# A change to a kernel

A Trainium2 kernel in raw Bass. Each change is traced through the code before it is run; then its result is given, and at the end why.

## The inputs

From the reference program:

~~~python
kernel_name = 'mk_conv_attn_hybrid_d4_conv_nchw128_r4_25f6aa'
~~~

The reference program's inputs, by name, type and shape:

~~~text
x: float32 [16, 32, 16, 16]
L0_conv_w_theta: float32 [4, 32]
L0_conv_w_phi: float32 [4, 32]
L0_conv_w_g: float32 [16, 32]
L0_conv_w_o: float32 [32, 16]
L0_conv_gamma: float32 [1]
L1_conv_gamma: float32 [32]
L1_conv_beta: float32 [32]
L1_conv_W_in: float32 [128, 32]
L1_conv_conv_w: float32 [64, 1, 4]
L1_conv_conv_b: float32 [64]
L1_conv_W_x: float32 [34, 64]
L1_conv_W_dt: float32 [64, 2]
L1_conv_b_dt: float32 [64]
L1_conv_A_log: float32 [64, 16]
L1_conv_D_skip: float32 [64]
L1_conv_W_out: float32 [32, 64]
L1_conv_W_p: float32 [32, 32]
L1_conv_b_p: float32 [32]
L1_conv_s1: float32 [1]
L1_conv_s2: float32 [1]
L2_attn_Wq: float32 [256, 32]
L2_attn_Wk: float32 [256, 32]
L2_attn_Wv: float32 [256, 32]
L2_attn_Wu: float32 [32, 256]
L2_attn_bu: float32 [32]
L2_ffn_router_w: float32 [32, 8]
L2_ffn_router_b: float32 [8]
L2_ffn_expert_w: float32 [8, 32, 32]
L2_ffn_expert_b: float32 [8, 32]
L3_attn_edge_index: int32 [2, 1048576]
L3_attn_edge_values: float32 [1048576]
L3_attn_positions: float32 [65536, 3]
L3_attn_qkv_w: float32 [32, 96]
L3_attn_qkv_b: float32 [96]
L3_attn_proj_w: float32 [32, 32]
L3_attn_proj_b: float32 [32]
L3_attn_gate_w: float32 [4, 1]
L3_attn_gate_b: float32 [4]
L3_ffn_ffn_w1: float32 [33, 19, 32, 128]
L3_ffn_ffn_b1: float32 [33, 19, 128]
L3_ffn_ffn_w2: float32 [33, 19, 128, 32]
L3_ffn_ffn_b2: float32 [33, 19, 32]
L3_ffn_wq: float32 [33, 19, 32, 32]
L3_ffn_wk: float32 [33, 19, 32, 32]
L3_ffn_wv: float32 [33, 19, 32, 32]
L3_ffn_wo: float32 [33, 19, 32, 32]
L3_ffn_attn_mask: bool [33, 19]
L3_ffn_ffn_mask: bool [33, 19]
~~~

## The kernel

This version passes the check below. Parts that the changes do not touch are left out, as marked.

~~~python
from contextlib import ExitStack
from itertools import islice
import concourse.bass as bass
from concourse import mybir
ALU = mybir.AluOpType
ACT = mybir.ActivationFunctionType
F32 = mybir.dt.float32
BF16 = mybir.dt.bfloat16
I32 = mybir.dt.int32
U32 = mybir.dt.uint32
U8 = mybir.dt.uint8
AX_X = mybir.AxisListType.X
AX_XY = mybir.AxisListType.XY
P = 128
C = 32
G = P // C
J = 4
N = 256
NT = J * N
HALF = 512
# ... lines 21 to 23 left out
def hybrid_kernel(nc, a, out):
    with ExitStack() as ctx:
        def sb(name, shape, dt=F32):
            return ctx.enter_context(nc.sbuf_tensor(name, shape, dt))
        def sem(name):
            return ctx.enter_context(nc.semaphore(name))
        ps = ctx.enter_context(nc.psum_tensor("ps", [P, 8, HALF], F32))
        def bank(k, n=1):
            return ps[:, k:k + n, :].rearrange("p a b -> p (a b)")
# ... lines 33 to 73 left out
        parts = late[0:BC, 0:J * HALF].bitcast(BF16)
# ... lines 75 to 77 left out
        work = sb("work", [P, 23 * NT])
        def area(at, n):
            return work[:, at * NT:(at + n) * NT]
# ... lines 81 to 104 left out
        x2 = sb("x2", [P, J, N + TAPS - 1])
        dA = sb("dA", [P, 2, NT])
        dBu = sb("dBu", [P, 2, NT])
        hst = sb("hst", [P, 2, NT])
        h_buf = [hst[:, 0, :], hst[:, 1, :], area(22, 1)]
        hC = sb("hC", [P, 2, NT])
        b_sb = sb("b_sb", [P, 2, NT])
        b_buf = [b_sb[:, 0, :], b_sb[:, 1, :], dA[:, 0, :], dA[:, 1, :]]
        b_rows = area(0, 1)
        b_dram = nc.dram_tensor("b_rows_all", [J, 2 * S, NT], F32, kind="Internal").ap()
        bn6 = sb("bn6", [P, J, 6])
        bn2 = sb("bn2", [P, J, 2])
        rs4 = sb("rs4", [P, J])
        H2 = 8
        WT = N // C
        wq2 = sb("wq2", [C, H2, C])
        wk2 = sb("wk2", [C, H2, C])
        wv2 = sb("wv2", [C, H2, C])
        wu_nat = sb("wu_nat", [C, H2 * C])
        wu_t = sb("wu_t", [C, H2 * C])
        w_km = sb("w_km", [P, H2, P])
        w_vu = sb("w_vu", [P, H2 * C])
        b_u = sb("b_u", [P, 1])
        band = sb("band", [P, 3, C])
        older, upto, after = band[:, 0, :], band[:, 1, :], band[:, 2, :]
# ... lines 130 to 144 stand in the diff
        rb_row = sb("rb_row", [1, G, E2])
        eb_bd = x2[0:G * E2, 0, 0:P]
        gate_t = area(13, 1)[0:G * E2, :]
        rank = sb("rank", [P, E2])
        TT = 2 * J
        lg = area(16, 1)[:, 0 * N:1 * N].rearrange("p (t e) -> p t e", e=E2)
        sel_a = area(16, 1)[:, 1 * N:2 * N].rearrange("p (t e) -> p t e", e=E2)
        sel_b = area(16, 1)[:, 2 * N:3 * N].rearrange("p (t e) -> p t e", e=E2)
        gate = area(16, 1)[:, 3 * N:4 * N].rearrange("p (t e) -> p t e", e=E2)
        top1 = sb("top1", [P, TT * G])
        top2 = sb("top2", [P, TT * G])
        mix = [area(14 + k, 1) for k in range(2)]
        EDGES = a["L3_attn_edge_values"].shape[0]
        EF = EDGES // P
        NCH = 4
        EC = EF // NCH
        SEG = 256
        SLOTS = 48
        CELLS = N * C
        CHUNK = 16
        GW = CHUNK
        SYMBOL = 6
        SPACE = SYMBOL + 1
        PLANES = 4
        flat2 = lambda t: t[:, :, :].rearrange("p a b -> p (a b)")
        e_row = [area(9 + 4 * k, 2).bitcast(I32) for k in range(3)] + [flat2(dA).bitcast(I32)]
        e_col = [area(11 + 4 * k, 2).bitcast(I32) for k in range(3)] + [flat2(dBu).bitcast(I32)]
# ... lines 172 to 174 left out
        k_a = hC[:, 1, SEG:2 * SEG].bitcast(I32)
        k_b = hC[:, 1, 2 * SEG:3 * SEG].bitcast(I32)
        k_key = hC[:, 1, 3 * SEG:4 * SEG].bitcast(I32)
        seg_bits = b_sb[:, 1, 0:SEG].bitcast(I32)
        top48 = b_sb[:, 1, SEG:SEG + SLOTS]
        d_a = b_sb[:, 1, 320:320 + SLOTS].bitcast(I32)
        d_b = b_sb[:, 1, 384:384 + SLOTS].bitcast(I32)
        d_c = b_sb[:, 1, 448:448 + SLOTS].bitcast(I32)
        d_row = b_sb[:, 1, 512:512 + SLOTS].bitcast(I32)
        d_col = b_sb[:, 1, 576:576 + SLOTS].bitcast(I32)
# ... lines 185 to 189 left out
        weight = sb("weight", [P, 1], I32)
        p_base = sb("p_base", [P, 2], I32)
# ... lines 192 to 198 left out
        inv_i = hC[:, 1, 0:G * 2 * C].rearrange("p (g c) -> p g c", g=G).bitcast(I32)
        symbols = hC[:, 1, G * 2 * C:G * 2 * C * PLANES].rearrange("p (g k c) -> p g k c", g=G, c=2 * C)
        g_row = dBu[:, 0, 0:GW].bitcast(I32)
        g_col = dBu[:, 1, 0:GW].bitcast(I32)
        g_x = hC[:, 0, SLOTS * C // 2:SLOTS * C // 2 + GW].bitcast(I32)
        g_u = hC[:, 0, SLOTS * C // 2 + GW:SLOTS * C // 2 + 2 * GW]
        over = sb("over", [P, 2])
        over_i = sb("over_i", [1, 1], I32)
# ... lines 207 to 229 left out
        added = work[:, 0:BL * G * KN].rearrange("p (b g k) -> p b g k", g=G, k=KN)
        k3 = work[:, 6 * NT:6 * NT + J * BL * G * KN].rearrange("p (s g k) -> p s g k", g=G, k=KN)
# ... lines 232 to 234 left out
        s3 = [work[:, (14 + 2 * k) * NT:(14 + 2 * k) * NT + G * BL * KN] for k in range(2)]
# ... lines 236 to 250 left out
        p4 = area(8, 1)[:, 0:HALF]
        pt4 = area(9, 1)[:, 0:HALF]
        y4 = area(10, 1)
        w4 = area(11, 1)[:, 0:4 * C].rearrange("p (k c) -> p k c", c=C)
        w1_4 = area(11, 1)[:, HALF:HALF + F]
        w2_4 = area(11, 1)[:, HALF + F:HALF + F + C]
        b1_4 = area(11, 1)[:, HALF + F + C:HALF + F + C + 1]
        b2_4 = area(11, 1)[:, HALF + F + C + 8:HALF + F + C + 9]
# ... lines 259 to 278 left out
        ctrl = sb("ctrl", [1, 1], I32)
# ... lines 280 to 343 left out
        qm_sb = sem("qm_sb")
        s2_ps = sem("s2_ps")
        v2_ps = sem("v2_ps")
        s2_read = sem("s2_read")
        v2_sb = sem("v2_sb")
# ... lines 349 to 354 left out
        o2_ps = sem("o2_ps")
# ... lines 356 to 475 left out
                    a["L2_ffn_expert_w"].rearrange("e d c -> d e c")
                yield eb_bd[E2 * g:E2 * g + E2, C * g:C * g + C], a["L2_ffn_expert_b"]
        n_ex = 16 * len(list(load_experts()))
        def load_w3():
            col = lambda v: v.rearrange("(c o) -> c o", o=1)
            qkv, qkv_b = a["L3_attn_qkv_w"], a["L3_attn_qkv_b"]
            hd = C // H3
            for g in range(G):
                r = slice(C * g, C * g + C)
                yield w_q3[r, r], qkv[:, 0:C]
                yield w_k3[r, r], qkv[:, C:2 * C]
                yield w_p3[r, r], a["L3_attn_proj_w"]
                yield b_q3[r, :], col(qkv_b)[0:C, :]
                yield b_k3[r, :], col(qkv_b)[C:2 * C, :]
                yield b_p3[r, :], col(a["L3_attn_proj_b"])
                for h in range(H3):
                    c = slice(2 * C + hd * h, 2 * C + hd * h + hd)
                    yield w_v3[r, h, hd * h:hd * h + hd], qkv[:, c]
                h, c = g, slice(2 * C + hd * g, 2 * C + hd * g + hd)
                yield b_v3[C * h + hd * h:C * h + hd * h + hd, :], col(qkv_b)[c, :]
                yield gate_w3[r, :], broadcast_rows(a["L3_attn_gate_w"][h, :], C)
                yield gate_b3[r, :], broadcast_rows(a["L3_attn_gate_b"][h:h + 1], C)
        n_w3 = 16 * len(list(load_w3()))
        n_w2 = 16 * len(list(load_w2()))
# ... lines 500 to 506 stand in the diff
            return dst, src if copies == 1 else broadcast_rows(src, copies)
        def load_attention_step(at):
            for k, name in enumerate(("wq", "wk", "wv", "wo")):
                yield step_weight(w4[:, k, :], name, at)
        def step_vector(name, at, copies):
            src = a["L3_ffn_" + name].rearrange("b o x -> (b o) x")[bass.ds(at, 1), :].rearrange("o x -> x o")
            return src if copies == 1 else broadcast_rows(src, copies)
        N_STEP = 16 * 4
        def step_flags(eng, active):
            code = eng.snap(active, min_val=0, max_val=4 * STEPS + 3)
            return code, code & 1, (code >> 1) & 1
        ATTN_PE = 3 + 3 * B
        ATTN_ACT = 3 + B
        ATTN_DVE = 2 + 3 * B
        FFN_PE = G + 1
        FFN_ACT = 3
        FIND, AFTER = 5, 3
        LINKS = 2 + FIND + AFTER
        FFN_DVE = 2
        def hold(eng, s_, value):
            eng.wait_ge(s_, value)
            eng.sem_inc(loop_passed, 1)
        def chained(eng, chain):
            count = [0]
# ... lines 531 to 535 left out
        def weigh_planes(eng, k, q):
            r = slice(CHUNK * q, CHUNK * (q + 1))
            return eng.tensor_tensor(plane_hot[k],
                                     col_hot[:, r, :].unsqueeze(2).to_broadcast([P, CHUNK, PLANES, C]),
                                     weighed[:, r, :].unsqueeze(3).to_broadcast([P, CHUNK, PLANES, C]),
                                     ALU.mult)
        def half(h):
            return slice(h * HALF, (h + 1) * HALF)
# ... lines 544 to 632 left out
        def _(pool):
# ... lines 634 to 636 left out
            nc.gpsimd.memset(zero_bf[:, :], 0.0)
            nc.gpsimd.memset(idle_bf[:, :], 0.0).then_inc(filled, 1)
# ... lines 639 to 651 left out
            link(nc.gpsimd.iota(ops_at[:, :].bitcast(I32), pattern=[[1, NOPS]], base=0, channel_multiplier=0))
# ... lines 653 to 703 left out
            nc.gpsimd.tensor_copy(pick_state[:, :, :, :],
                                  diag[0:BC, :].rearrange("p (v n) -> p n v", v=2).unsqueeze(3)
                                  .to_broadcast([BC, S, 2, 64])).then_inc(w_rows_sb, 1)
            pool.wait_ge(w1_dve, 1)
            for v, w in ((0, w_in1), (1, w_in2)):
                last = nc.gpsimd.tensor_tensor(w_taps[:, v, :, :],
                                               w[:, 0:64].unsqueeze(1).to_broadcast([P, TAPS, 64]),
# ... lines 711 to 717 left out
            for h in range(G):
                r = slice(C * h, C * h + C)
                link(nc.gpsimd.affine_select(out=older[r, :], in_=older[r, :], compare_op=ALU.is_gt,
                                             fill=0.0, base=0, pattern=[[1, C]], channel_multiplier=-1))
                link(nc.gpsimd.affine_select(out=upto[r, :], in_=upto[r, :], compare_op=ALU.is_ge,
                                             fill=0.0, base=0, pattern=[[1, C]], channel_multiplier=-1))
                link(nc.gpsimd.affine_select(out=after[r, :], in_=after[r, :], compare_op=ALU.is_gt,
# ... lines 725 to 769 left out
                if i >= 1:
                    gather(i - 1)
            gather(J * S - 1)
            assert J * S == 2 * C
            pool.wait_ge(x_new, 2 * 2)
            nc.gpsimd.memset(xpad[:, :, 0:C], 0.0).then_inc(filled, 1)
            nc.gpsimd.memset(eb_bd, 0.0)
            nc.gpsimd.memset(e_bd, 0.0).then_inc(filled, 1)
            pool.wait_ge(over_sb, 1)
            more = pool.value_load(over_i[0:1, 0:1], min_val=0, max_val=P)
            with pool.If(more > 0):
                pool.wait_ge(gathered, 16 * 2 * C)
                with pool.Fori(0, EDGES // (P * GW)) as t:
                    for k, dst in ((0, g_row), (1, g_col)):
                        src = a["L3_attn_edge_index"][k, :].rearrange("(t p f) -> t p f", p=P, f=GW)
                        nc.gpsimd.dma_start(dst, src[bass.ds(t, 1), :, :].rearrange(
                            "o p f -> (o p) f")).then_inc(gen_in, 16)
                    pool.wait_ge(gen_done, t + 1)
                    pool.sem_inc(loop_passed, 1)
                pool.wait_ge(tab_dve, 2)
                for i in range(2 * C):
                    gather(i, gathered_again)
                pool.wait_ge(gathered_again, 16 * 2 * C)
            pairs = lambda s: s.rearrange("p (s k) -> p s k", k=C)
# ... lines 794 to 817 stand in the diff
            pool.wait_ge(hit_sb, 1)
            for k in range(2):
                nc.gpsimd.dma_start(bias_dram[k, :].rearrange("(s p c) -> p s c", s=2, c=C),
                                    hit[:, :, k, :]).then_inc(bias_out, 16)
            pool.wait_ge(bias_out, 32)
            for h in range(H3):
                for k, dst in ((0, wgt), (1, msk)):
                    nc.gpsimd.dma_start(dst[C * h:C * h + C, :, 0:C],
                                        bias_dram[k, :].rearrange("(b q c) -> q b c", b=BL, c=C)
                                        ).then_inc(bias_in, 16)
            pool.wait_ge(x_new, 2 * 3)
            link(nc.gpsimd.iota(code_base, pattern=[[-4 * NOPS, NB], [-4, NOPS]], base=4 * STEPS,
                                channel_multiplier=0, allow_small_or_imprecise_dtypes=True))
            nc.gpsimd.memset(k3, 0.0).then_inc(filled, 1)
        @block.scalar
        def _(act):
            def edge_floats(c):
                act.wait_ge(dma_e[c], 32)
                last = nc.scalar.activation(e_key[c], e_row[c], ACT.Copy, scale=-65536.0)
                if c > 0:
                    last = nc.scalar.activation(e_col[c].bitcast(F32), e_col[c], ACT.Copy)
                last.then_inc(row_sb, 1)
            act.wait_ge(filled, FILLED["nat"])
            for dst, src in load_w0(QUERY_KEY):
# ... lines 842 to 942 left out
                    act.wait_ge(scan_done, i - 1)
                if i == 0:
                    act.wait_ge(dt_sb, 1)
                elif n == 0:
                    act.wait_ge(dt_later, j)
                src = dt_act[:, j * NT:(j + 1) * NT].rearrange("p (b t) -> p b t", t=N)
                dst = dA_ps[i % 2].rearrange("p (b t) -> p b t", t=N)
                nc.scalar.activation(dst[:, :, 1:], src[:, :, 1:], ACT.Exp,
                                     scale=a_neg[:, n:n + 1]).then_inc(dA_sb, 1)
            norm_steps(2, eps5)
            act.wait_ge(w2_ps, 1)
            act.wait_ge(filled, FILLED["w2"])
            for g in range(G):
                r = slice(C * g, C * g + C)
                nc.scalar.activation(w_km[r, :, r], bank(6)[r, 0:H2 * C].rearrange("p (h c) -> p h c", c=C),
                                     ACT.Copy, scale=float(C) ** -0.5)
            nc.scalar.activation(w_vu[:, :], bank(7)[:, 0:H2 * C], ACT.Copy).then_inc(w2_sb, 1)
            norm_steps(3, eps5)
            def query_heads(h):
                act.wait_ge(qm_ps, h + 1)
                nc.scalar.activation(qm[:, :, h, :], bank(QM_BANK[h], 2).rearrange("p (t q) -> p t q", q=C),
                                     ACT.Copy).then_inc(qm_sb, 1)
            def window_keys(u):
                act.wait_ge(s2_ps, u + 1)
# ... lines 967 to 984 stand in the diff
            act.wait_ge(gate_ps, 1)
            nc.scalar.activation(gate_t, bank(0, 2)[0:G * E2, :], ACT.Copy).then_inc(gate_copied, 1)
            norm_steps(5, eps5)
            act.wait_ge(dma_w3, n_w3)
            link(nc.scalar.activation(b_qh[:, :], head_scale[:, :], ACT.Copy, scale=b_q3[:, :]))
            act.wait_ge(qkv3_ps, 1)
            for h in range(H3):
                last = nc.scalar.activation(q3[:, :, h, :], bank(4, 2).rearrange("p (s q) -> p s q", q=C),
                                            ACT.Identity, bias=b_qh[:, h:h + 1],
                                            scale=head_scale[:, h:h + 1])
            last.then_inc(q3_sb, 1)
            for jp in range(2):
                act.wait_ge(v3_ps, jp + 1)
                nc.scalar.activation(v3[jp].rearrange("p (g n) -> p g n", g=G),
                                     bank(4 * jp, 4).rearrange("p (g n) -> p g n", g=G),
                                     ACT.Identity, bias=b_v3[:, :]).then_inc(v3_sb, 1)
            for jp in range(2):
                for j in (2 * jp, 2 * jp + 1):
                    act.wait_ge(s3_shift, j + 1)
                    nc.scalar.activation(s3[j % 2], s3[j % 2], ACT.Exp).then_inc(s3_exp, 1)
                for j in (2 * jp, 2 * jp + 1):
                    act.wait_ge(o3_ps, j + 1)
                    nc.scalar.activation(o3[:, j * N:(j + 1) * N], bank(4 * (j % 2))[:, 0:N],
                                         ACT.Copy).then_inc(o3_sb, 1)
# ... lines 1009 to 1052 left out
        def _(dve):
# ... lines 1054 to 1092 left out
            seg = lambda t: t.rearrange("p (s m) -> p s m", m=64)
            per_seg = lambda t, h: t[:, 16 * h:16 * h + 16]
            wide = lambda t, h: per_seg(t, h).unsqueeze(2).to_broadcast([P, 16, 64])
            for h in range(2):
                dve.wait_ge(first_ps, FIRST_PS["logits"] + h)
                link(V.tensor_reduce(per_seg(mx0, h), seg(bank(4 + 2 * h, 2)), AX_X, ALU.max))
                V.tensor_tensor(seg(pixels(att, h)), seg(bank(4 + 2 * h, 2)), wide(mx0, h),
                                ALU.subtract).then_inc(shifted0, 1)
            for h in range(2):
                dve.wait_ge(first_sb, FIRST_SB["exp"] + h)
                link(V.tensor_reduce(per_seg(sm0, h), seg(pixels(att, h)), AX_X, ALU.add))
                link(V.reciprocal(per_seg(rs0, h), per_seg(sm0, h)))
                V.tensor_tensor(seg(pixels(att, h)), seg(pixels(att, h)), wide(rs0, h), ALU.mult).then_inc(prob0, 1)
# ... lines 1106 to 1154 left out
            link(V.tensor_tensor(k_b, k_b, cand_i.bitcast(I32), ALU.bitwise_or))
# ... lines 1156 to 1161 left out
            def slot_fields(slots, base, link):
                n = slice(0, slots)
                t = top48[:, n].bitcast(I32)
                link(V.tensor_scalar(d_a[:, n], t, 13, CELLS - 1, ALU.logical_shift_right, ALU.bitwise_and))
                link(V.tensor_scalar(d_b[:, n], t, 8191, None, ALU.bitwise_and))
                link(V.tensor_tensor(d_b[:, n], d_b[:, n], base.to_broadcast([P, slots]), ALU.bitwise_or))
# ... lines 1168 to 1180 left out
                return V.tensor_tensor(col_hot[:, n, :],
                                       rows_at[:, 0:C].unsqueeze(1).to_broadcast([P, slots, C]),
                                       d_col[:, n].unsqueeze(2).to_broadcast([P, slots, C]), ALU.is_equal)
# ... lines 1184 to 1193 left out
            def planes_to_table(dst, base, link):
# ... lines 1195 to 1197 left out
                link(V.tensor_scalar(inv_i, weights.bitcast(I32), 23, None, ALU.logical_shift_right))
                link(V.tensor_scalar(inv_i, inv_i, -1, 254, ALU.mult, ALU.add))
                link(V.tensor_scalar(inv_i, inv_i, 23, None, ALU.logical_shift_left))
                link(V.tensor_tensor(symbols, shares, inv_i.bitcast(F32).unsqueeze(2)
                                     .to_broadcast([P, G, k3_, 2 * C]), ALU.mult))
# ... lines 1203 to 1208 left out
                link(V.tensor_tensor(number, number, base.unsqueeze(2).to_broadcast([P, G, 2 * C]), ALU.add))
# ... lines 1210 to 1230 left out
            V.tensor_copy(over_i[:, :], bank(0)[0:1, HALF - 1:HALF]).then_inc(over_sb, 1)
# ... lines 1232 to 1291 left out
                                          ALU.logical_shift_left))
                    glink(V.tensor_copy(k_a[:, 0:GW], rows_at[:, 0:GW]))
                    glink(V.tensor_tensor(k_b[:, 0:GW], k_b[:, 0:GW], k_a[:, 0:GW], ALU.bitwise_or))
                    glink(V.tensor_scalar(k_a[:, 0:GW], g_u, float(N), -1.0, ALU.is_lt, ALU.mult))
                    glink(V.tensor_scalar(k_b[:, 0:GW], k_b[:, 0:GW], 1 << 30, None, ALU.bitwise_or))
                    glink(V.tensor_tensor(k_key[:, 0:GW], k_b[:, 0:GW], k_a[:, 0:GW], ALU.bitwise_and))
                    sort_slots(k_key[:, 0:GW].bitcast(F32), GW // 8, glink)
                    glink(slot_fields(GW, p_base[:, 1:2], glink))
                    hot_rows(0, 0)
                    weigh_planes(V, 0, 0).then_inc(gen_slots, 1)
                    dve.wait_ge(gen_ps, t + 1)
                    V.tensor_copy(planes, ps[:, 0:4, 0:N]).then_inc(gen_sb, 1)
                    dve.wait_ge(gen_t, t + 1)
                    glink(planes_to_table(tab_new[:, :], g_base[:, 1, :], glink))
                    glink(V.tensor_tensor(tab[:, :], tab[:, :], tab_new[:, :], ALU.max))
                    glink(V.tensor_scalar(g_base[:, 1, :], g_base[:, 1, :], float(P * GW), None, ALU.add))
                    dve.sem_inc(gen_done, 1)
                    assert inside[0] == GEN, inside[0]
                table_indices(flink).then_inc(tab_dve, 1)
            def norm(k):
                for h in range(2):
                    norm_half(k, h, xn).then_inc(normed, 1)
            dve.wait_ge(filled, FILLED["alone"])
            for h in range(2):
# ... lines 1316 to 1331 stand in the diff
                link(V.tensor_reduce(sm2[:, u % 2, :], s2_buf[u % 3].rearrange("p (s k) -> p s k", k=C),
                                     AX_X, ALU.add))
                V.reciprocal(sm2[:, u % 2, :], sm2[:, u % 2, :]).then_inc(s2_scale, 1)
            def window_probs(u):
                dve.wait_ge(s2_prob, u + 1)
# ... lines 1337 to 1359 stand in the diff
            flat3 = lambda t: t[:, :, :].rearrange("p b k -> p (b k)")
            def bias_and_gates():
                dve.wait_ge(bias_in, 16 * 2 * H3)
                dg = diag[:, :].unsqueeze(1).to_broadcast([P, BL, C])
                link(V.memset(wgt[:, :, C:KN], 1.0))
                link(V.memset(msk[:, :, C:KN], 1.0))
                link(V.tensor_tensor(gate3[:, :, :], wgt[:, :, 0:C], dg, ALU.mult))
                link(V.tensor_tensor(wgt[:, :, 0:C], wgt[:, :, 0:C], gate3[:, :, :], ALU.subtract))
                link(V.tensor_tensor(wgt[:, :, 0:C], wgt[:, :, 0:C], dg, ALU.add))
                link(V.tensor_tensor(msk[:, :, 0:C], msk[:, :, 0:C], dg, ALU.max))
                dve.wait_ge(dma_w3, n_w3)
                link(V.tensor_scalar(gate3[:, :, :], wgt[:, :, 0:C], gate_w3[:, :], gate_b3[:, :], ALU.mult,
                                     ALU.add))
                link(V.tensor_tensor(gate3[:, :, :], gate3[:, :, :], msk[:, :, 0:C], ALU.mult))
                link(V.tensor_tensor(node_gate[:, 0:1], gate_w3[:, :], gate_b3[:, :], ALU.add))
                link(V.tensor_scalar(node_gate[:, 0:1], node_gate[:, 0:1], 1.0 / C, None, ALU.mult))
                link(V.tensor_scalar(gate3[:, :, :], gate3[:, :, :], node_gate[:, 0:1], None, ALU.add))
                link(V.tensor_scalar(flat3(msk), flat3(msk), -1.0, 1e30, ALU.add, ALU.mult))
                spread_g = lambda t: t[:, :, :].unsqueeze(2).to_broadcast([P, BL, G, KN])
                link(V.tensor_tensor(added, spread_g(msk), spread_g(wgt), ALU.add))
            norm(4)
            wide8 = lambda t: t[:, :].unsqueeze(2).to_broadcast([P, TT * G, E2])
            ranks = rank[:, :].unsqueeze(1).to_broadcast([P, TT * G, E2])
            dve.wait_ge(lg_ps, 1)
# ... lines 1384 to 1403 left out
            for t in range(TT):
# ... lines 1405 to 1409 left out
                w = gate[:, G * t:G * t + G, :].unsqueeze(3)
                V.tensor_tensor(mix[t % 2].rearrange("p (e g c) -> p g e c", e=E2, g=G),
                                bank(4 + 2 * (t % 2), 2).rearrange("p (g e c) -> p g e c", g=G, c=C),
                                w.to_broadcast([P, G, E2, C]), ALU.mult).then_inc(ex_sb, 1)
# ... lines 1414 to 1430 left out
            def block_scores(j):
# ... lines 1432 to 1439 left out
                V.tensor_tensor(keys, keys, mx3[:, k, :].unsqueeze(2).to_broadcast([P, G * BL, KN]),
                                ALU.subtract).then_inc(s3_shift, 1)
            def block_probs(j):
# ... lines 1443 to 1450 left out
                link(V.tensor_tensor(a_, keys[:, :, 0:C], mx3[:, k, :].unsqueeze(2)
                                     .to_broadcast([P, G * BL, C]), ALU.add))
                link(V.tensor_tensor(a_, a_, sm3[:, k, :].unsqueeze(2).to_broadcast([P, G * BL, C]), ALU.mult))
                four = a3[k].rearrange("p (b g k) -> p b g k", g=G, k=C)
                link(V.tensor_tensor(four, four, gate3[:, :, :].unsqueeze(2).to_broadcast([P, BL, G, C]),
# ... lines 1456 to 1475 left out
            def find_step(link):
                link(V.max(best8[:, :], h_t[0:1, 0:NOPS]))
                link(V.max_index(best8_i[:, :], best8[:, :], h_t[0:1, 0:NOPS]))
                link(V.tensor_tensor(one_hot[:, :], ops_at[:, :], best8_i[:, 0:1].to_broadcast([1, NOPS]),
                                     ALU.is_equal))
                link(V.tensor_tensor(picked, codes_left, one_hot[:, :].unsqueeze(1)
                                     .to_broadcast([1, NB, NOPS]), ALU.mult))
                link(V.max(code8[:, :], picked.rearrange("p b o -> p (b o)")))
                return V.tensor_copy(ctrl[:, :], code8[:, 0:1])
            def drop_blocks(link):
                link(V.tensor_scalar(later[:, :], code_top[:, :], code8[:, 0:1], None, ALU.is_lt))
                link(V.tensor_tensor(codes_left, codes, later[:, :].unsqueeze(2).to_broadcast([1, NB, NOPS]),
# ... lines 1488 to 1504 left out
            with dve.Fori(0, ROUNDS) as outer:
                with dve.If_ne(active, 0):
                    with dve.Fori(0, ROUNDS) as inner:
                        i = outer * ROUNDS + inner
                        with dve.If_ne(active, 0):
                            code, attends, feeds = step_flags(dve, active)
                            ATTN_LINKS = 3 * B + 1
                            with dve.If(attends > 0):
# ... lines 1513 to 1516 left out
                                for b in range(B):
# ... lines 1518 to 1523 left out
                                    V.tensor_tensor(p4.rearrange("p (h k) -> p h k", h=2),
                                                    p4.rearrange("p (h k) -> p h k", h=2),
                                                    mx4.unsqueeze(2).to_broadcast([P, 2, N]),
# ... lines 1527 to 1566 left out
        def _(pe):
            T = nc.tensor
            def keep_warm(count, k):
                for _ in range(count):
                    T.matmul(bank(k), zero_bf[:, :], idle_bf[:, :], start=True, stop=True, skip_group_check=True)
            def both_halves(k, weight, src):
                for h in range(2):
                    last = T.matmul(bank(k + h), weight, src[:, h * HALF:(h + 1) * HALF],
# ... lines 1575 to 1577 left out
            keep_warm(12, 7)
# ... lines 1579 to 1582 left out
            keep_warm(4, 5)
# ... lines 1584 to 1603 left out
            keep_warm(12, 3)
# ... lines 1605 to 1626 left out
            keep_warm(10, 7)
# ... lines 1628 to 1642 left out
            def input_taps(q):
                part, jp = q // 2, q % 2
                for k in range(TAPS if part == 0 else 1):
                    for v, src, w in ((0, x1, w_in1), (1, x2, w_in2)):
                        for g in range(G):
                            r = slice(C * g, C * g + C)
                            first = k if part == 0 else TAPS - 1
                            last = T.matmul(bank(4 * (1 - jp) + g)[64 * v:64 * v + 64, :],
                                            w_taps[r, v, k, :] if part == 0 else w[r, 64:128],
                                            src[r, 2 * jp:2 * jp + 2, first:first + N], start=(k == 0),
                                            stop=(part == 1 or k == TAPS - 1), skip_group_check=True)
# ... lines 1654 to 1663 left out
            def clear_planes():
                for g in range(G):
                    r = slice(C * g, C * g + C)
                    last = T.matmul(bank(g)[:, 0:2 * P], zero_bf[r, :],
                                    zero_bf[r, :].unsqueeze(1).to_broadcast([C, 2, P]), start=True,
                                    stop=False, skip_group_check=True)
                return last
            def put_chunk(k, ends):
                for s_ in range(CHUNK):
                    for g in range(G):
                        r = slice(C * g, C * g + C)
                        last = T.matmul(bank(g)[:, 0:N], plane_hot[k][r, s_, :, :].rearrange("p k c -> p (k c)"),
                                        row_hot[k][r, s_, :], start=False, stop=(ends and s_ == CHUNK - 1),
                                        skip_group_check=True)
# ... lines 1678 to 1690 left out
            def state_rows(k, at):
                for h in range(2):
                    for j in range(J):
                        last = T.matmul(bank(at + h)[2 * S * j:2 * S * (j + 1), :],
                                        w_rows[:, k, :, :].rearrange("p v n -> p (v n)"),
                                        u_act[:, j * NT + h * HALF:j * NT + (h + 1) * HALF], start=True,
                                        stop=(k == 0), skip_group_check=True)
                return last
            def part_left(r):
                pe.wait_ge(part_round, r)
                for h in range(2):
                    last = T.matmul(bank(6 + h), minus[:, :], c_part[r - 1][:, half(h)], start=False,
                                    stop=r == PARTS - 1, skip_group_check=True)
# ... lines 1704 to 1713 left out
            T.matmul(bank(0)[0:1, HALF - 1:HALF], over[:, 0:1], one_col[:, :], start=True, stop=True,
                     skip_group_check=True)
# ... lines 1716 to 1724 left out
            def spread_c(i):
# ... lines 1726 to 1729 left out
                for h in range(2):
                    last = T.matmul(bank(2 + h), pick_state[:, n, :, :].rearrange("p v i -> p (v i)"),
                                    parts[:, j * NT + h * HALF:j * NT + (h + 1) * HALF],
                                    start=True, stop=True)
                last.then_inc(c_ps, 1)
            def add_state(i):
                j, n = i // S, i % S
                if n == 0:
                    if j > 0:
                        pe.wait_ge(gated, j)
                    for h in range(2):
                        T.matmul(bank(6 + h), skip_diag[:, :],
                                 u_act[:, j * NT + h * HALF:j * NT + (h + 1) * HALF], start=True, stop=False)
                pe.wait_ge(hc_done, i + 1)
                for h in range(2):
                    last = T.matmul(bank(6 + h), ident[:, :], hC[:, i % 2, h * HALF:(h + 1) * HALF],
# ... lines 1746 to 1754 left out
            for h in range(2):
                for w, src in ((skip_1, x1), (skip_2, x2)):
                    T.matmul(bank(h), w, src[:, 2 * h:2 * h + 2, TAPS - 1:], start=(src is x1), stop=False,
                             skip_group_check=True)
            add_state(J * S - 1)
            pe.wait_ge(gated, J)
            for b in range(B):
                j, g = b // G, b % G
                last = T.matmul(bank(j // 2)[C * g:C * g + C, N * (j % 2):N * (j % 2) + N], wout_t[:, :],
                                z_act[:, b * N:(b + 1) * N], start=False, stop=True, skip_group_check=True)
# ... lines 1765 to 1769 left out
            for h in range(H2):
# ... lines 1771 to 1779 left out
            def stream_norm(k, news, free):
# ... lines 1781 to 1783 left out
                keep_warm(1, free)
                for h in range(2):
                    pe.wait_ge(squared, 2 * k - 1 + h)
                    one_half(2, averager[:, :], sq, h).then_inc(variance, 1)
                keep_warm(6, free)
            pe.wait_ge(over_sb, 1)
            more = pe.value_load(over_i[0:1, 0:1], min_val=0, max_val=P)
            with pe.If(more > 0):
                pe.wait_ge(w2_sb, 1)
                with pe.Fori(0, EDGES // (P * GW)) as t:
                    pe.wait_ge(gen_slots, t + 1)
                    pe.sem_inc(loop_passed, 1)
                    clear_planes()
                    put_chunk(0, True).then_inc(gen_ps, 1)
                    pe.wait_ge(gen_sb, t + 1)
                    turn_planes().then_inc(gen_t, 1)
                pe.wait_ge(gen_done, EDGES // (P * GW))
            pe.wait_ge(filled, FILLED["mask"])
            stream_norm(3, 2, 4)
            pe.wait_ge(normed, 2 * 2)
            pe.wait_ge(w2_sb, 1)
            def project(h):
                k = QM_BANK[h]
                for i in range(2):
# ... lines 1808 to 1879 stand in the diff
            rb = rb_row[:, :, :].rearrange("p g e -> p (g e)")
            pe.wait_ge(dma_ex, n_ex)
            ebd = e_bd[:, :, :].rearrange("p g e -> p (g e)")
            for t in range(TT):
                o = bank(4)[:, t * G * E2:(t + 1) * G * E2]
                T.matmul(o, one_row[:, :], rb, start=True, stop=False)
                last = T.matmul(o, xn[:, t * P:t * P + P], r_bd[:, :, :].rearrange("p g e -> p (g e)"),
                                start=False, stop=True)
            last.then_inc(lg_ps, 1)
            def combine(t):
                o = bank(2 + t // 4)[:, P * (t % 4):P * (t % 4) + P]
                T.matmul(o, eb_bd, gate_t[:, t * P:t * P + P], start=True, stop=False)
                pe.wait_ge(ex_sb, t + 1)
                for e in range(E2):
                    last = T.matmul(o, mix[t % 2][:, P * e:P * e + P], ident[:, :], start=False,
                                    stop=(e == E2 - 1))
                last.then_inc(y2_part, 1)
            for t in range(TT):
                if t == 0:
                    pe.wait_ge(lg_shifted, 1)
                if t >= 2:
                    pe.wait_ge(ex_sb, t - 1)
                for k in range(2):
                    o = bank(4 + 2 * (t % 2) + k)
                    last = T.matmul(o, xn[:, t * P:t * P + P], ebd[:, k * HALF:(k + 1) * HALF], start=True,
# ... lines 1905 to 1921 left out
            for jp in range(2):
# ... lines 1923 to 1925 left out
                for g in range(G):
                    last = T.matmul(bank(4 * jp + g), w_v3[C * g:C * g + C, :, :].rearrange("p h c -> p (h c)"),
                                    xn[C * g:C * g + C, jp * HALF:(jp + 1) * HALF], start=True, stop=True)
# ... lines 1929 to 1964 left out
            def per_batch(k, weight, src):
                for g in range(G):
                    r = slice(C * g, C * g + C)
                    for h in range(2):
                        last = T.matmul(bank(k + h)[r, :], weight[r, :], src[r, h * HALF:(h + 1) * HALF],
# ... lines 1970 to 1975 left out
            with pe.Fori(0, ROUNDS) as outer:
                with pe.If_ne(active, 0):
                    with pe.Fori(0, ROUNDS) as inner:
                        i = outer * ROUNDS + inner
                        with pe.If_ne(active, 0):
# ... lines 1981 to 2020 left out
                            with pe.If(feeds > 0):
                                keep_warm(4, 7)
# ... lines 2023 to 2025 left out
                                for g in range(G):
                                    r = slice(C * g, C * g + C)
                                    for h in range(2):
                                        last = T.matmul(bank(2 * g + h), w1_4[r, :], h4[r, h * HALF:(h + 1) * HALF],
# ... lines 2030 to 2032 left out
                                for g in (0, 2, 1, 3):
# ... lines 2034 to 2037 left out
                                    for h in range(2):
                                        last = T.matmul(bank(h)[C * g:C * g + C, :], w2_4,
                                                        hid[:, g * NT + h * HALF:g * NT + (h + 1) * HALF],
                                                        start=True, stop=True)
                                last.then_inc(ffn_pe, 1)
                                keep_warm(8, 7)
# ... lines 2044 to 2076 left out
~~~

## The check

Each version is built for the chip and then run in the instruction-level simulator with its race detector on. The run must end, and the outputs must be finite and agree with the reference within bounds. A version can fail by a data race, a semaphore race, a deadlock, NaN or inf, wrong values, a read of memory that it has not written, or a refusal by the build. The simulator fills memory that was never written with NaN and refuses most reads of bytes that still belong to an earlier tile.

## Change 1, to the kernel above

~~~diff
--- before.py
+++ after.py
@@ -130,15 +130,16 @@
         idle_bf = sb("idle_bf", [P, HALF], BF16)
         zero_bf = sb("zero_bf", [P, P], BF16)
         qm = area(0, 8).rearrange("p (t h q) -> p t h q", h=H2, q=C)
-        s2_buf = [work[:, 8 * NT + k * HALF:8 * NT + (k + 1) * HALF] for k in range(3)]
-        pt_buf = [work[:, 8 * NT + (3 + k) * HALF:8 * NT + (4 + k) * HALF] for k in range(2)]
-        lu_buf = [work[:, 11 * NT + k * NT:11 * NT + (k + 1) * NT].rearrange("p (g m w q) -> p g m w q", g=2, m=WT, w=2)
-                  for k in range(2)]
-        vm_buf = [work[:, 13 * NT + k * HALF:13 * NT + (k + 1) * HALF] for k in range(4)]
+        s2_buf = [area(8 + k, 1) for k in range(3)]
+        pt_buf = [area(11 + k, 1) for k in range(2)]
+        lu_buf = [area(13 + 2 * k, 2).rearrange("p (g m w q) -> p g m w q", g=G, m=WT, w=2) for k in range(2)]
+        vm_buf = [area(19 + k, 1) for k in range(2)]
         PAD = C + N
         xpad = work[:, 17 * NT:17 * NT + J * PAD].rearrange("p (j t) -> p j t", t=PAD)
-        mx2 = sb("mx2", [P, 2, 16])
-        sm2 = sb("sm2", [P, 2, 16])
+        UNITS = 2 * J
+        SEGS = G * WT
+        mx2 = sb("mx2", [P, 2, SEGS])
+        sm2 = sb("sm2", [P, 2, SEGS])
         E2 = 8
         r_bd = sb("r_bd", [P, G, E2])
         e_bd = x1[:, :, :].rearrange("p j t -> p (j t)")[:, 0:NT].rearrange("p (g e) -> p g e", g=G)
@@ -500,7 +501,7 @@
         n_w0 = 16 * len(list(load_w0(QUERY_KEY + VALUE)))
         n_wo = 16 * len(list(load_wo()))
         n_w1 = 16 * len(list(load_w1()))
-        QM_BANK = (0, 2, 4, 0) + (4,) * 4
+        QM_BANK = (0, 2, 4, 6) + (6,) * 4
         def step_weight(dst, name, at, copies=G):
             src = a["L3_ffn_" + name].rearrange("b o x y -> (b o) x y")[bass.ds(at, 1), :, :] \
                 .rearrange("o x y -> (o x) y")
@@ -794,24 +795,24 @@
             def window_weights(u):
                 pool.wait_ge(s2_scale, u + 1)
                 nc.gpsimd.tensor_tensor(pairs(s2_buf[u % 3]), pairs(s2_buf[u % 3]),
-                                        sm2[:, u % 2, :].unsqueeze(2).to_broadcast([P, 16, C]),
+                                        sm2[:, u % 2, :].unsqueeze(2).to_broadcast([P, SEGS, C]),
                                         ALU.mult).then_inc(s2_prob, 1)
             def window_bands(u):
-                src = pt_buf[u % 2].rearrange("p (g m q) -> p g m q", g=2, m=WT)
+                src = pt_buf[u % 2].rearrange("p (g m q) -> p g m q", g=G, m=WT)
                 dst = lu_buf[u % 2]
                 pool.wait_ge(p2_t, u + 1)
                 if u >= 2:
                     pool.wait_ge(o2_ps, u - 1)
                 nc.gpsimd.tensor_tensor(dst[:, :, :, 0, :], src,
-                                        upto.unsqueeze(1).unsqueeze(1).to_broadcast([P, 2, WT, C]), ALU.mult)
+                                        upto.unsqueeze(1).unsqueeze(1).to_broadcast([P, G, WT, C]), ALU.mult)
                 nc.gpsimd.tensor_tensor(dst[:, :, 0:WT - 1, 1, :], src[:, :, 1:, :],
-                                        after.unsqueeze(1).unsqueeze(1).to_broadcast([P, 2, WT - 1, C]),
+                                        after.unsqueeze(1).unsqueeze(1).to_broadcast([P, G, WT - 1, C]),
                                         ALU.mult).then_inc(p2_sb, 1)
-            for u in range(16):
+            for u in range(UNITS):
                 window_weights(u)
                 if u >= 1:
                     window_bands(u - 1)
-            window_bands(15)
+            window_bands(UNITS - 1)
             pool.wait_ge(gathered, 16 * 2 * C)
             nc.gpsimd.tensor_tensor(hit[:, :, 0, :], hit[:, :, 0, :], hit[:, :, 1, :],
                                     ALU.mult).then_inc(hit_sb, 1)
@@ -967,18 +968,20 @@
                 if u >= 3:
                     act.wait_ge(p2_t, u - 2)
                 nc.scalar.activation(s2_buf[u % 3].rearrange("p (s k) -> p s k", k=C),
-                                     bank(2 * (u % 2), 2).rearrange("p (s w k) -> p s w k", w=2, k=C)[:, :, 1, :],
+                                     bank(0, 4).rearrange("p (s w k) -> p s w k", w=2, k=C)[:, :, 1, :],
                                      ACT.Copy).then_inc(s2_copied, 1)
             for h in range(4):
                 query_heads(h)
             window_keys(0)
-            for u in range(16):
-                if u < 15:
-                    window_keys(u + 1)
+            for u in range(UNITS):
+                if u < 2:
+                    query_heads(4 + 2 * u)
                 act.wait_ge(s2_shifted, u + 1)
                 nc.scalar.activation(s2_buf[u % 3], s2_buf[u % 3], ACT.Exp).then_inc(s2_exp, 1)
-                if u < 4:
-                    query_heads(4 + u)
+                if u < UNITS - 1:
+                    window_keys(u + 1)
+                if u < 2:
+                    query_heads(5 + 2 * u)
             norm_steps(4, eps5)
             act.wait_ge(lg_shifted, 1)
             nc.scalar.activation(gate[:, :, :], gate[:, :, :], ACT.Exp).then_inc(lg_exp, 1)
@@ -1316,16 +1319,17 @@
                 dve.wait_ge(rstd_sb, 2 * 3 - 1 + h)
                 V.tensor_tensor(xpad[:, 2 * h:2 * h + 2, C:], bank(h).rearrange("p (j t) -> p j t", t=N),
                                 rstd[:, half(h)].rearrange("p (j t) -> p j t", t=N), ALU.mult).then_inc(normed, 1)
-            def window_scores(u):
-                s = s2_buf[u % 3]
-                seg = s.rearrange("p (s k) -> p s k", k=C)
+            def window_merge(u):
+                seg = s2_buf[u % 3].rearrange("p (s k) -> p s k", k=C)
                 dve.wait_ge(s2_copied, u + 1)
-                V.copy_predicated(seg, older.bitcast(I32).unsqueeze(1).to_broadcast([P, 16, C]),
-                                  bank(2 * (u % 2), 2).rearrange("p (s w k) -> p s w k", w=2, k=C)[:, :, 0, :]
+                V.copy_predicated(seg, older.bitcast(I32).unsqueeze(1).to_broadcast([P, SEGS, C]),
+                                  bank(0, 4).rearrange("p (s w k) -> p s w k", w=2, k=C)[:, :, 0, :]
                                   ).then_inc(s2_read, 1)
+            def window_shift(u):
+                seg = s2_buf[u % 3].rearrange("p (s k) -> p s k", k=C)
                 dve.wait_ge(s2_read, u + 1)
                 link(V.tensor_reduce(mx2[:, u % 2, :], seg, AX_X, ALU.max))
-                V.tensor_tensor(seg, seg, mx2[:, u % 2, :].unsqueeze(2).to_broadcast([P, 16, C]),
+                V.tensor_tensor(seg, seg, mx2[:, u % 2, :].unsqueeze(2).to_broadcast([P, SEGS, C]),
                                 ALU.subtract).then_inc(s2_shifted, 1)
             def window_sums(u):
                 dve.wait_ge(s2_exp, u + 1)
@@ -1337,23 +1341,26 @@
                 if u >= 2:
                     dve.wait_ge(p2_sb, u - 1)
                 V.transpose(pt_buf[u % 2], s2_buf[u % 3]).then_inc(p2_t, 1)
-            def window_values(u):
-                dve.wait_ge(v2_ps, u + 1)
-                if u >= 4:
-                    dve.wait_ge(o2_ps, u - 3)
-                for g in range(2):
-                    last = V.transpose(vm_buf[u % 4][:, g * N:(g + 1) * N], bank(4 + g)[:, 0:N])
+            def window_values(u, pair):
+                dve.wait_ge(v2_ps, 2 * u + pair + 1)
+                if u >= 2 and pair == 0:
+                    dve.wait_ge(o2_ps, u - 1)
+                for d in range(2):
+                    g = 2 * pair + d
+                    last = V.transpose(vm_buf[u % 2][:, g * N:(g + 1) * N], bank(4 + d)[:, 0:N])
                 last.then_inc(v2_sb, 1)
-            for u in range(18):
-                if u < 16:
-                    window_scores(u)
-                if 1 <= u < 17:
+            for u in range(UNITS + 2):
+                if u < UNITS:
+                    window_merge(u)
+                    window_values(u, 0)
+                    window_shift(u)
+                if 1 <= u <= UNITS:
                     window_sums(u - 1)
                 if u >= 2:
                     window_probs(u - 2)
-                if u < 16:
-                    window_values(u)
-            dve.wait_ge(o2_ps, 16)
+                if u < UNITS:
+                    window_values(u, 1)
+            dve.wait_ge(o2_ps, UNITS)
             for h in range(2):
                 V.scalar_tensor_tensor(X[:, half(h)], bank(6 + h), b_u[:, :], X[:, half(h)], ALU.add,
                                        ALU.add).then_inc(x_new, 1)
@@ -1808,72 +1815,72 @@
                     last = T.matmul(bank(k + i), w_km[:, h, :], xpad[:, 2 * i:2 * i + 2, C:],
                                     start=True, stop=True)
                 last.then_inc(qm_ps, 1)
-            for h in range(3):
+            for h in range(4):
                 project(h)
-            pe.wait_ge(qm_sb, 1)
-            project(3)
-            for k in range(2):
-                T.matmul(bank(6 + k), zero_bf[:, :], idle_bf[:, :], start=True, stop=False,
-                         skip_group_check=True)
+            def clear_outputs():
+                pe.wait_ge(qm_sb, H2)
+                for k in range(2):
+                    T.matmul(bank(6 + k), zero_bf[:, :], idle_bf[:, :], start=True, stop=False,
+                             skip_group_check=True)
             def unit(u):
-                return u // 8, u // 2 % 4, u % 2
+                return u // J, u % J
             def unit_scores(u):
-                hg, j, gp = unit(u)
-                if u < 2:
+                hg, j = unit(u)
+                if u == 0:
                     pe.wait_ge(qm_sb, 4)
                 else:
-                    pe.wait_ge(s2_read, u - 1)
-                if u == 8:
-                    pe.wait_ge(qm_sb, H2)
-                for d in range(2):
-                    keep_warm(2, 2 * (u % 2) + d)
+                    pe.wait_ge(s2_read, u)
+                for g in range(G):
+                    keep_warm(1, g)
                 for m in range(WT):
-                    for d in range(2):
-                        g = 2 * gp + d
+                    for g in range(G):
                         r = slice(C * g, C * g + C)
-                        last = T.matmul(bank(2 * (u % 2) + d)[:, 2 * C * m:2 * C * m + 2 * C],
+                        last = T.matmul(bank(g)[:, 2 * C * m:2 * C * m + 2 * C],
                                         qm[r, j * WT + m, 4 * hg:4 * hg + 4, :].rearrange("p h q -> p (h q)"),
                                         xpad[r, j, m * C:m * C + 2 * C], start=True, stop=True)
                 last.then_inc(s2_ps, 1)
-            def unit_values(u):
-                hg, j, gp = unit(u)
-                if u >= 1:
-                    pe.wait_ge(v2_sb, u)
-                if u <= 4:
-                    pe.wait_ge(qm_sb, 3 if u == 0 else 4 + u)
+            def unit_values(u, pair):
+                hg, j = unit(u)
+                if u + pair > 0:
+                    pe.wait_ge(v2_sb, 2 * u + pair)
                 for d in range(2):
-                    g = 2 * gp + d
+                    g = 2 * pair + d
                     r = slice(C * g, C * g + C)
                     last = T.matmul(bank(4 + d)[:, 0:N], w_vu[r, 4 * hg * C:4 * (hg + 1) * C],
                                     xpad[r, j, C:], start=True, stop=True)
                 last.then_inc(v2_ps, 1)
             def unit_output(u):
-                hg, j, gp = unit(u)
+                hg, j = unit(u)
                 pe.wait_ge(p2_sb, u + 1)
-                pe.wait_ge(v2_sb, u + 1)
+                pe.wait_ge(v2_sb, 2 * u + 2)
                 for m in range(WT):
                     w = 2 if m < WT - 1 else 1
-                    for d in range(2):
-                        g = 2 * gp + d
+                    for g in range(G):
                         q0 = j % 2 * N + m * C
                         last = T.matmul(bank(6 + j // 2)[C * g:C * g + C, q0:q0 + w * C],
-                                        vm_buf[u % 4][:, d * N + m * C:d * N + m * C + C],
-                                        lu_buf[u % 2][:, d, m, 0:w, :].rearrange("p w q -> p (w q)"), start=False,
-                                        stop=(u == 15 and m == WT - 1), skip_group_check=True)
+                                        vm_buf[u % 2][:, g * N + m * C:g * N + m * C + C],
+                                        lu_buf[u % 2][:, g, m, 0:w, :].rearrange("p w q -> p (w q)"), start=False,
+                                        stop=(u == UNITS - 1 and m == WT - 1), skip_group_check=True)
                 last.then_inc(o2_ps, 1)
             unit_scores(0)
-            unit_values(0)
-            for u in range(16):
-                if u < 15:
+            unit_values(0, 0)
+            for u in range(UNITS):
+                if u < 2:
+                    pe.wait_ge(qm_sb, 4 + 2 * u)
+                    project(4 + 2 * u)
+                if u == 2:
+                    clear_outputs()
+                unit_values(u, 1)
+                if u < UNITS - 1:
                     unit_scores(u + 1)
-                if u < 4:
-                    pe.wait_ge(v2_sb, u + 1)
-                    project(4 + u)
-                if u < 15:
-                    unit_values(u + 1)
-                if u >= 3:
-                    unit_output(u - 3)
-            for u in range(13, 16):
+                if u < 2:
+                    pe.wait_ge(qm_sb, 5 + 2 * u)
+                    project(5 + 2 * u)
+                if u >= 2:
+                    unit_output(u - 2)
+                if u < UNITS - 1:
+                    unit_values(u + 1, 0)
+            for u in range(UNITS - 2, UNITS):
                 unit_output(u)
             stream_norm(4, 3, 4)
             pe.wait_ge(normed, 2 * 3)
~~~

### Trace

1. Hunks in order.
 - Allocation: `s2_buf`, `pt_buf`, `lu_buf`, `vm_buf` become whole areas: s2 in 8 to 10, pt in 11 to 12, lu in 13 to 16, vm in 19 to 20 (two buffers instead of four). `UNITS` is 8, `SEGS` is 32, and `mx2`/`sm2` double.
 - `QM_BANK`: heads 3 to 7 all use banks 6 and 7.
 - Pool: `window_weights` and `window_bands` widen to `SEGS` and `G`, with 8 units.
 - Scalar: `window_keys` reads `bank(0, 4)`; `query_heads` is reordered.
 - Vector: `window_scores` splits into merge and shift; `window_values(u, pair)` counts `v2_ps` and `v2_sb` twice per unit and waits on `o2_ps`.
 - Tensor: `project` runs for four heads first; `clear_outputs` is new; scores use banks 0 to 3, values use banks 4 and 5 in pairs, and outputs lag by two units.

2. Shapes. N is 256 and C is 32, so `WT` is 8 and `SEGS` is 32.
 - 32 segments of 32 give 1024 columns, one area for `s2_buf`.
 - `lu_buf` needs 4*8*2*32 = 2048, two areas.
 - `vm_buf` needs 4*256 = 1024, one area.
 - `xpad` starts at 17*NT and holds 4*288 = 1152 columns, ending at 18*NT + 128. Area 19 starts beyond that.
 - `bank(0, 4)` has 2048 columns, which is 32*2*32.
 All fit. `mx2` and `sm2` grow by 128 bytes each per partition; the SBUF total cannot be formed from the printed lines.

3. Do heads on banks 6 and 7 collide with the older contents? Scalar reads `bank(6)` and `bank(7)` for `w_km` and `w_vu`, ending in `.then_inc(w2_sb, 1)`. Tensor has `pe.wait_ge(w2_sb, 1)` before `project(3)`. Head 4 is written after `pe.wait_ge(qm_sb, 4)`, and heads 5, 6 and 7 wait for 5, 6 and 7. Each overwrite follows the read of the preceding head, so this is ordered.

4. Scores. `unit_scores(0)` waits `qm_sb` 4, so heads 0 to 3 have been read from banks 0 to 7. For u of 1 and above it waits `s2_read` u. Merge u-1 raises that, and it itself follows `s2_copied` u, which covers the Scalar read. Row groups `r` for different g write different banks g, so here two row tiles never access the same bank at the same time, which the Trainium skill's PSUM page requires. Within a pair, values do likewise, with banks 4 and 5 for the two row groups.

5. Could `qm` be read before heads 4 to 7 exist? They are first read at u = 4, where hg is 1. `clear_outputs` at u = 2 waits `qm_sb` 8 earlier on the same engine's stream. That closes it.

6. Now the values handshake, with numbers. Tensor: `unit_values(0, 0)` has u + pair = 0 and no wait, and raises `v2_ps` to 1.
 - Trip u = 0: wait `qm_sb` 4, project(4). `unit_values(0, 1)` waits `v2_sb` 1. Scores(1) wait `s2_read` 1. Wait `qm_sb` 5, project(5). `unit_values(1, 0)` waits `v2_sb` 2.
 - Vector trip 0: merge(0), values(0, 0) raises `v2_sb` to 1, shift(0), values(0, 1) raises it to 2.
 - Scalar trip 0: head 4 (`qm_ps` 5), exp 0, keys(1) (`s2_ps` 2), head 5 (`qm_ps` 6).
 Each wait is met by something issued earlier on the other stream.

7. Trip u = 1.
 - Tensor: wait `qm_sb` 6, project(6). `unit_values(1, 1)` waits `v2_sb` 3, raised by Vector values(1, 0), which has no `o2_ps` wait because u is 1. Scores(2) wait `s2_read` 2. Wait `qm_sb` 7, project(7). `unit_values(2, 0)` waits `v2_sb` 4, raised by values(1, 1), after shift(1) and sums(0), and raises `v2_ps` to 5.
 - Scalar: head 6, exp 1, keys(2) (`s2_ps` 3), head 7 (`qm_ps` 8).
 All are reachable.

8. Trip u = 2 on Tensor: `clear_outputs()` waits `qm_sb` 8, which is reached. Next comes `unit_values(2, 1)`: u + pair is 3, so `pe.wait_ge(v2_sb, 2 * u + pair)` waits for 5. Who raises the fifth? The order on Vector is (0,0), (0,1), (1,0), (1,1), (2,0), so values(2, 0) must finish.

9. Vector trip 2: merge(2), whose `s2_copied` 3 comes from keys(2), then `window_values(2, 0)`. It waits `v2_ps` 2*2 + 0 + 1 = 5, which is met. Then `if u >= 2 and pair == 0: dve.wait_ge(o2_ps, u - 1)` waits `o2_ps` 1. The only printed increment of `o2_ps` is the end of `unit_output`, and the first call is `unit_output(0)` under `if u >= 2: unit_output(u - 2)`. In trip 2 that line comes after `unit_values(u, 1)`, after `unit_scores(u + 1)`.

10. Does anything break this circle? Tensor stands at `v2_sb` >= 5 ahead of `unit_output(0)`; Vector stands at `o2_ps` >= 1 ahead of the transposes that raise `v2_sb` to 5. The tensor-engine page lets only LDWEIGHTS be pulled ahead, and matmuls stay in program order, so `unit_output(0)` cannot overtake. The circle holds on every schedule.

11. `unit_output(0)` has a further need: `p2_sb` 1, which needs `p2_t` 1 from `window_probs(0)`, called on Vector in trip 2 after values(2, 0). So even an earlier output call would meet the same Vector stall. The `o2_ps` wait itself is issued ahead of the transpose that the output depends on.

12. Other places before the stall: `s2_buf` reuse starts at u = 3 and is not reached; `vm_buf` 0 and 1 are each filled once; `lu_buf` is not yet written. Some older users of areas 8 to 10 and 19 to 20, such as `e_row` and `e_col`, belong to edge work whose ordering lies partly in omitted lines. No printed line shows an unordered access there. Operands of the widened Pool calls all lie in SBUF, so GpSimd touches no PSUM.

13. Weighing: shapes, banks and query heads close. The circle in steps 8 to 11 is certain: Tensor waits for `v2_sb` 5, Vector for `o2_ps` 1, both at unit 2. The forecast is a hang, with Scalar and Pool then stopped behind them.

Verdict before the run: it deadlocks (chance of passing: 3 in 100).

### Result

The version deadlocked.

~~~text
DeadlockException: Deadlock detected!
simulate(): machine quiescent with 58 timeline(s) still parked — deadlock:
  core 0 I-1334: parked on SemWait { wait: SyncWait { sync_type: semaphore, id: 174, ant_name: Some("s2_scale"), wait_mode: sem_ge_imm, wait_value: Some(2), wait_reg: None }, receive_overhead_ns: 35 }
  core 0 I-1716: parked on SemWait { wait: SyncWait { sync_type: semaphore, id: 172, ant_name: Some("s2_shifted"), wait_mode: sem_ge_imm, wait_value: Some(3), wait_reg: None }, receive_overhead_ns: 8 }
  core 0 I-3201: parked on SemWait { wait: SyncWait { sync_type: semaphore, id: 178, ant_name: Some("o2_ps"), wait_mode: sem_ge_imm, wait_value: Some(1), wait_reg: None }, receive_overhead_ns: 7 }
[cut]
~~~

## Trying a fix

Steps 8 to 11 found it. I-3201 is Vector's `o2_ps` >= 1 in `window_values(2, 0)`; `s2_shifted` 3 is Scalar awaiting `window_shift(2)`, and `s2_scale` 2 is Pool awaiting `window_sums(1)`, both behind that wait. Tensor's `v2_sb` 5 is not shown; the message is cut.

~~~diff
--- before.py
+++ after.py
@@ -1353,5 +1353,4 @@
                 if u < UNITS:
                     window_merge(u)
-                    window_values(u, 0)
                     window_shift(u)
                 if 1 <= u <= UNITS:
@@ -1360,4 +1359,5 @@
                     window_probs(u - 2)
                 if u < UNITS:
+                    window_values(u, 0)
                     window_values(u, 1)
             dve.wait_ge(o2_ps, UNITS)
@@ -1871,4 +1871,6 @@
                 if u == 2:
                     clear_outputs()
+                if u >= 2:
+                    unit_output(u - 2)
                 unit_values(u, 1)
                 if u < UNITS - 1:
@@ -1877,6 +1879,4 @@
                     pe.wait_ge(qm_sb, 5 + 2 * u)
                     project(5 + 2 * u)
-                if u >= 2:
-                    unit_output(u - 2)
                 if u < UNITS - 1:
                     unit_values(u + 1, 0)
~~~

In trip u, Vector now reaches sums u-1 and probs u-2 before the `o2_ps` wait, so Pool can finish bands u-2. Tensor issues output u-2 before it waits for `v2_sb` 2u+1, and at u = 2 still after `clear_outputs`. Every count and both `vm_buf` guards stay, and no space is added. The remaining risk is a second fault behind the stall, such as areas 19 and 20 against users in left-out lines. Chance of passing: 83 in 100.

The patched version passed the check.

The pass confirms the cause and that both moves together suffice; neither was tested alone. The patched version was not run on a chip. It cures the circle and keeps two `vm_buf` buffers. It gives up the `window_values(u, 0)` transposes between merge and shift, and it puts `unit_output(u - 2)` ahead of `unit_values(u, 1)` and `unit_scores(u + 1)`.

## Why change 1 failed

The rule comes from the code: a wait must not stand ahead of the work that its increment needs. Before the change, four `vm_buf` buffers let the guard lag by four units, and `window_values(u)` closed Vector's trip, behind `window_probs(u - 2)`. The Trainium skill's page on hangs lists unsatisfiable semaphore waits as a cause, and its PSUM page makes Vector's queue FIFO, so a chip would hang too (not run).

The trace in hindsight. The trace's forecast was right. Steps 8 to 10 decided it, and step 11 added the dependence through `window_probs(0)`, which is why the order on Vector had to change as well as the order on Tensor.

The printed waits of Scalar and Pool bear out step 13's words that both stop behind the circle. Step 12 left the earlier users of the areas open because they rest partly on omitted lines. The patched version's pass with the same areas, 19 and 20 for `vm_buf` included, shows only that the simulator found no fault there.

To carry over. When a change cuts the buffers of a ring, or moves a reuse wait or the work that it waits for, recompute the reuse wait against the consumer's lag, and check on both engines' streams that the increment awaited does not itself need something issued after that wait.
